# A change to a kernel

A Trainium2 kernel in raw Bass. Each change is traced through the code before it is run; then its result is given, and at the end why.

## The kernel

This version passes the check below. Lines that stand in the diff are not repeated here, as marked.

~~~python
# ... lines 1 to 41 stand in the diff
            return ctx.enter_context(nc.sbuf_tensor(name, shape, dt))
        def pb(name, shape, dt=fp32):
            return ctx.enter_context(nc.psum_tensor(name, shape, dt))
        def sem(name):
            return ctx.enter_context(nc.semaphore(name))
        ids_sb = sb("ids_sb", [P, T, FG], i32)
        pick_ids = sb("pick_ids", [V, FP, B], i32)
        pick_half = sb("pick_half", [V, 2, B], fp16)
        row_int = sb("row_int", [V, 2, CM], i32)
        row_no = sb("row_no", [V, 2, CM])
        table = sb("table", [V, 2, CM, D])
        parts = sb("parts", [V, 2, 3, CM, D], bf16)
        hot = sb("hot", [V, 2, CM, B], bf16)
# ... lines 55 to 61 stand in the diff
        w3_sb = sb("w3_sb", [P, N2])
        b1_sb = sb("b1_sb", [P, N1])
        b2_sb = sb("b2_sb", [P, N2])
        h1 = sb("h1", [P, N1, P])
        h2 = sb("h2", [P, N2, P])
        y_sb = sb("y_sb", [1, B])
        psT = pb("psT", [P, 2, 4, P])
# ... lines 69 to 75 stand in the diff
        pad_zero = sem("pad_zero")
        w1_in = sem("w1_in")
        w2_in = sem("w2_in")
# ... lines 79 to 85 stand in the diff
        half_ready = sem("half_ready")
        hot_ready = sem("hot_ready")
        high_ready = sem("high_ready")
        rest_ready = sem("rest_ready")
# ... lines 90 to 103 stand in the diff
        h1_dve = sem("h1_dve")
        h1_act = sem("h1_act")
        h2_dve = sem("h2_dve")
# ... lines 107 to 144 stand in the diff
            sp.dma_start(ids_sb[:, :, :], ids.rearrange("(t p) f -> p t f", p=P)).then_inc(ids_in, 16)
            for k in range(FP):
# ... lines 147 to 171 stand in the diff
        @block.gpsimd
        def _(pool):
            pool.memset(ident[:, :], 0.0).then_inc(ident_zero, 1)
            pool.wait_ge(ident_zero, 1)
            pool.affine_select(out=ident[:, :], in_=ident[:, :], compare_op=ALU.not_equal, fill=1.0, base=0,
                               pattern=[[-1, P]], channel_multiplier=1).then_inc(ident_ready, 1)
            pool.iota(row_int[:, 0, :], pattern=[[1, CM]], base=0, channel_multiplier=min(CH)).then_inc(row_int_ready, 1)
            pool.iota(row_int[:, 1, :], pattern=[[1, CM]], base=0, channel_multiplier=max(CH)).then_inc(row_int_ready, 1)
# ... lines 180 to 249 stand in the diff
                    for k in range(N1):
# ... lines 251 to 286 stand in the diff
                last.then_inc(hot_ready, 1)
            def split_rest(k):
                whole = table[:, k % 2, 0:CH[k], :]
                dve.wait_ge(high_ready, k + 1)
                dve.tensor_tensor(whole, whole, parts[:, k % 2, 0, 0:CH[k], :], ALU.subtract).then_inc(rest_ready, 1)
            def split_low(k):
# ... lines 293 to 389 stand in the diff
    from concourse.bass_utils import run_bass_kernel_spmd
# ... lines 391 to 417 stand in the diff
~~~

## The check

Each version is built for the chip and then run in the instruction-level simulator with its race detector on. The run must end, and the outputs must be finite and agree with the reference within bounds. A version can fail by a data race, a semaphore race, a deadlock, NaN or inf, wrong values, a read of memory that it has not written, or a refusal by the build. The simulator fills memory that was never written with NaN and refuses most reads of bytes that still belong to an earlier tile.

## Change 1, to the kernel above

~~~diff
--- before.py
+++ after.py
@@ -1,41 +1,42 @@
 import concourse.bass as bass
 from concourse import mybir
 from contextlib import ExitStack
-def dlrm_tower(nc, dense_rows, ids, picked_ids, tables, w1_rows, b1_cols, w2, b2_cols, w3_cols, out):
+def dlrm_tower(nc, dense_rows, ids, picked_ids, gathered_tables, picked_tables,
+               w1_chunks, b1_cols, w2, b2_cols, w3_cols, out):
     fp32 = mybir.dt.float32
+    bf16 = mybir.dt.bfloat16
+    fp16 = mybir.dt.float16
+    i32 = mybir.dt.int32
     ALU = mybir.AluOpType
     ACT = mybir.ActivationFunctionType
     P = 128
-    bf16 = mybir.dt.bfloat16
-    fp16 = mybir.dt.float16
-    i32 = mybir.dt.int32
     B, FG = ids.shape
     FP = picked_ids.shape[0]
     F = FG + FP
-    D = tables[0].shape[1]
+    D = gathered_tables[0].shape[1]
     T = B // P
     S = 4
     G = P // S
     Q = 32
-    SF = S * F
-    QUADS = [list(range(f, min(f + 4, FG))) for f in range(0, FG, 4)]
+    PLACE = list(range(FG - LATE)) + list(range(F - LATE, F))
+    ODD = (FG - LATE) % 4
+    QUADS = ([list(range(ODD))] if ODD else []) + [list(range(f, f + 4)) for f in range(ODD, FG, 4)]
     NQ = len(QUADS)
-    V = 125
-    CH = [tables[f].shape[0] // V for f in range(FG, F)]
-    CM = max(CH)
+    PICK_AT = FG - LATE
     GB = 4
     GU = 2 * GB
     U = G // GU
-    K = (F - 1) // 2
-    J = F + K
-    I = 9
-    NC = F // I
-    PAIRS = I * K
+    J = F - 1
+    W = (J - LATE) // 2
     DN = dense_rows.shape[0]
-    DENSE = [(0, P - PAIRS), (P - PAIRS, DN), (DN, DN)]
-    ROWS = [PAIRS + b - a for a, b in DENSE]
+    BLOCK_ROWS = [W * W, W * W, W * W, J * LATE]
+    ROWS = BLOCK_ROWS[:3] + [BLOCK_ROWS[3] + DN]
+    NC = len(ROWS)
     N1 = w2.shape[0] // P
     N2 = w2.shape[1] // P
+    V = 125
+    CH = [t.shape[0] // V for t in picked_tables]
+    CM = max(CH)
     ctx = ExitStack()
     with ctx:
         def sb(name, shape, dt=fp32):
@@ -55,7 +56,7 @@
         ident = sb("ident", [P, P])
         rows = sb("rows", [P, 2, FG, D])
         ET = sb("ET", [P, T, G, S, Q])
-        gram = sb("gram", [P, 2, F, G])
+        gram = sb("gram", [P, 2, J, G])
         zT = sb("zT", [P, T, NC, P])
         w1_sb = sb("w1_sb", [P, NC, N1 * P])
         w2_sb = sb("w2_sb", [P, N1, N2 * P])
@@ -69,7 +70,11 @@
         psG = pb("psG", [P, 2, 2, 512])
         psH = pb("psH", [P, 2, 4, P])
         psY = psH[0:1, 0, 3, :]
-        scratch = nc.dram_tensor("pairs_scratch", (T, P, J, G), fp32, kind="Internal").ap()
+        def h1_psum(t, n):
+            return psG[:, n // 2, n % 2, 0:P] if t == T - 1 else psH[:, n // 2, n % 2, :]
+        psP = psG[:, :, 0, :]
+        early = nc.dram_tensor("early_pairs", (T, 2, P, W * G), fp32, kind="Internal").ap()
+        late = nc.dram_tensor("late_pairs", (T, P, LATE * G), fp32, kind="Internal").ap()
         ids_in = sem("ids_in")
         ident_zero = sem("ident_zero")
         ident_ready = sem("ident_ready")
@@ -79,7 +84,7 @@
         small_in = sem("small_in")
         dense_in = sem("dense_in")
         gathered = [[sem(f"gathered_{t}_{q}") for q in range(NQ)] for t in range(T)]
-        pick_ids_in = sem("pick_ids_in")
+        pick_ids_in = [sem(f"pick_ids_in_{k}") for k in range(FP)]
         row_int_ready = sem("row_int_ready")
         row_no_ready = sem("row_no_ready")
         table_in = [sem(f"table_in_{k}") for k in range(FP)]
@@ -90,14 +95,17 @@
         middle_ready = sem("middle_ready")
         low_ready = sem("low_ready")
         filled = sem("filled")
+        picked = sem("picked")
+        picked_out = sem("picked_out")
         et_dve = sem("et_dve")
         et_act = sem("et_act")
         multiplied = sem("multiplied")
         gram_dve = sem("gram_dve")
         gram_act = sem("gram_act")
-        scratch_in = [sem(f"scratch_in_{t}") for t in range(T)]
-        z_in = [sem(f"z_in_{t}") for t in range(T)]
-        z_last_in = sem("z_last_in")
+        early_out = [sem(f"early_out_{t}") for t in range(T)]
+        late_out = [sem(f"late_out_{t}") for t in range(T)]
+        early_in = [sem(f"early_in_{t}") for t in range(T)]
+        late_in = [sem(f"late_in_{t}") for t in range(T)]
         l1_done = sem("l1_done")
         l2_done = sem("l2_done")
         l3_done = sem("l3_done")
@@ -107,38 +115,32 @@
         h2_act = sem("h2_act")
         y_ready = sem("y_ready")
         out_done = sem("out_done")
-        fills = []
-        for q in range(max(FP, NQ)):
-            fills += [("pick", k, None) for k in range(q, min(q + 1, FP))]
-            fills += [("quad", 0, x) for x in range(q, min(q + 1, NQ))]
-        FIRST = len(fills)
-        fills += [("quad", t, q) for t in range(1, T) for q in range(NQ)]
-        BY_DVE = [n >= FIRST and n % 2 == 0 for n in range(len(fills))]
+        BY_DVE = [n >= NQ and n % 2 == 0 for n in range(T * NQ)]
         def wait_copied(eng, n):
             if sum(BY_DVE[:n]):
                 eng.wait_ge(et_dve, sum(BY_DVE[:n]))
             if n - sum(BY_DVE[:n]):
                 eng.wait_ge(et_act, n - sum(BY_DVE[:n]))
-        def ring_views(n):
-            kind, t, q = fills[n]
-            if kind == "pick":
-                return (ET[:, :, :, :, FG + t],
-                        psT[:, n % 2, :, :].rearrange("d t (s g) -> d t g s", s=S))
-            fs = QUADS[q]
-            return (ET[:, t, :, :, fs[0]:fs[-1] + 1],
+        def quad_views(n):
+            fs = QUADS[n % NQ]
+            at = PLACE[fs[0]]
+            return (ET[:, n // NQ, :, :, at:at + len(fs)],
                     psT[:, n % 2, 0:len(fs), :].rearrange("d f (s g) -> d g s f", s=S))
-        def gram_view(t, u, s):
-            m = t * U + u
-            src = psG[Q * s:Q * (s + 1), m % 2, :, 0:GB * SF].rearrange(
-                "i b (g c) -> i b g c", c=SF)[:, :, :, F * s:F * (s + 1)]
-            dst = gram[Q * s:Q * (s + 1), t % 2, :, GU * u:GU * (u + 1)].rearrange(
-                "i j (b g) -> i b g j", b=2)
+        def units_of(t):
+            blocks = [(0, J)] if t < T - 1 else [(0, J - LATE)]
+            units = [(t, GU * u, GU, GB, a, b) for a, b in blocks for u in range(U)]
+            if t == T - 1:
+                units += [(t, G // 2 * h, G // 2, G // 2, J - LATE, J) for h in range(2)]
+            return units
+        UNITS = [u for t in range(T) for u in units_of(t)]
+        EARLY_UNITS = len(UNITS) - 2
+        def unit_views(m, s):
+            t, g, n, per_bank, a, b = UNITS[m]
+            w = b - a
+            src = psG[Q * s:Q * (s + 1), m % 2, 0:n // per_bank, 0:per_bank * S * w].rearrange(
+                "i b (g c) -> i b g c", c=S * w)[:, :, :, w * s:w * (s + 1)]
+            dst = gram[Q * s:Q * (s + 1), t % 2, a:b, g:g + n].rearrange("i j (b g) -> i b g j", g=per_bank)
             return dst, src
-        def read_pairs(eng, t, c, landed):
-            for s in range(S):
-                first = scratch[t, Q * s + I * c, I * c + 1:I * c + 2, :]
-                src = bass.AP(first.tensor, first.offset, [[(J + 1) * G, I], [G, K], [1, G]])
-                eng.dma_start(zT[0:PAIRS, t, c, G * s:G * (s + 1)], src).then_inc(landed, 16)
         block = ctx.enter_context(nc.Block())
         @block.sync
         def _(sp):
@@ -147,25 +149,48 @@
                 if k >= 2:
                     sp.wait_ge(low_ready, k - 1)
                 sp.dma_start(table[:, k % 2, 0:CH[k], :],
-                             tables[FG + k].rearrange("(p c) d -> p c d", c=CH[k])).then_inc(table_in[k], 16)
-            for c in range(NC):
-                sp.dma_start(w1_sb[0:ROWS[c], c, :], w1_rows[sum(ROWS[:c]):sum(ROWS[:c + 1]), :]).then_inc(w1_in, 16)
-            for c, (a, b) in enumerate(DENSE):
-                if b > a:
-                    sp.dma_start(zT[PAIRS:PAIRS + b - a, :, c, :],
-                                 dense_rows[a:b, :].rearrange("k (t p) -> k t p", p=P)).then_inc(dense_in, 16)
+                             picked_tables[k].rearrange("(p c) d -> p c d", c=CH[k])).then_inc(table_in[k], 16)
+            sp.dma_start(w1_sb[:, :, :], w1_chunks).then_inc(w1_in, 16)
+            sp.dma_start(zT[BLOCK_ROWS[3]:ROWS[3], :, 3, :],
+                         dense_rows.rearrange("k (t p) -> k t p", p=P)).then_inc(dense_in, 16)
             sp.dma_start(w2_sb[:, :, :], w2.rearrange("(k p) n -> p k n", p=P)).then_inc(w2_in, 16)
             sp.dma_start(b1_sb[:, :], b1_cols).then_inc(small_in, 16)
             sp.dma_start(b2_sb[:, :], b2_cols).then_inc(small_in, 16)
             sp.dma_start(w3_sb[:, :], w3_cols).then_inc(small_in, 16)
-            for t in range(T):
+            def write_early(t):
+                sp.dma_start(early[t].rearrange("b p c -> p b c"),
+                             gram[:, t % 2, 0:2 * W, :].rearrange("p (b j) g -> p b (j g)", b=2)
+                             ).then_inc(early_out[t], 16)
+            def write_late(t):
+                sp.dma_start(late[t], gram[:, t % 2, 2 * W:J, :].rearrange("p j g -> p (j g)")
+                             ).then_inc(late_out[t], 16)
+            def read_rows(t, c, block, i0, ni, w, landed):
+                src = block.rearrange("(s i) (j g) -> s i j g", s=S, g=G)[:, i0:i0 + ni, :, :].rearrange(
+                    "s i j g -> (i j) s g")
+                sp.dma_start(zT[0:ni * w, t, c, :].rearrange("r (s g) -> r s g", s=S), src).then_inc(landed, 16)
+            def read_early(t):
+                sp.wait_ge(early_out[t], 16)
+                read_rows(t, 0, early[t, 0], 0, W, W, early_in[t])
+                read_rows(t, 1, early[t, 1], 0, W, W, early_in[t])
+                read_rows(t, 2, early[t, 1], W, W, W, early_in[t])
+            def read_late(t):
+                sp.wait_ge(late_out[t], 16)
+                read_rows(t, 3, late[t], 0, J, LATE, late_in[t])
+            for t in range(T - 1):
                 sp.wait_ge(gram_dve, U * (t + 1))
                 sp.wait_ge(gram_act, U * (t + 1))
-                sp.dma_start(scratch[t, :, 0:F, :], gram[:, t % 2, :, :]).then_inc(scratch_in[t], 16)
-                sp.dma_start(scratch[t, :, F:J, :], gram[:, t % 2, 0:K, :]).then_inc(scratch_in[t], 16)
-                sp.wait_ge(scratch_in[t], 32)
-                for c in range(NC - 1 if t == T - 1 else NC):
-                    read_pairs(sp, t, c, z_in[t])
+                write_early(t)
+                write_late(t)
+                read_early(t)
+                read_late(t)
+            sp.wait_ge(gram_dve, EARLY_UNITS)
+            sp.wait_ge(gram_act, EARLY_UNITS)
+            write_early(T - 1)
+            read_early(T - 1)
+            sp.wait_ge(gram_dve, len(UNITS))
+            sp.wait_ge(gram_act, len(UNITS))
+            write_late(T - 1)
+            read_late(T - 1)
             sp.wait_ge(y_ready, T)
             sp.dma_start(out.rearrange("b o -> o b"), y_sb[:, :]).then_inc(out_done, 16)
             sp.wait_ge(out_done, 16)
@@ -180,70 +205,79 @@
             pool.wait_ge(ids_in, 16)
             for t in range(T):
                 if t >= 2:
-                    pool.wait_ge(filled, fills.index(("quad", t - 2, NQ - 1)) + 1)
+                    pool.wait_ge(filled, NQ * (t - 1))
                 for q in range(NQ):
                     for f in QUADS[q]:
                         pool.indirect_dma_start(
-                            out=rows[:, t % 2, f, :], out_offset=None, in_=tables[f],
+                            out=rows[:, t % 2, f, :], out_offset=None, in_=gathered_tables[f],
                             in_offset=bass.IndirectOffsetOnAxis(ap=ids_sb[:, t, f:f + 1], axis=0),
                         ).then_inc(gathered[t][q], 16)
-            pool.wait_ge(scratch_in[T - 1], 32)
-            read_pairs(pool, T - 1, NC - 1, z_last_in)
         @block.tensor
         def _(pe):
             def transposes(n):
-                _, t, q = fills[n]
+                t, q = divmod(n, NQ)
                 pe.wait_ge(gathered[t][q], 16 * len(QUADS[q]))
                 if n >= 2:
                     wait_copied(pe, n - 1)
                 for x, f in enumerate(QUADS[q]):
                     last = pe.transpose(psT[:, n % 2, x, :], rows[:, t % 2, f, :], ident[:, :])
                 last.then_inc(filled, 1)
-            def pick(n):
-                k = fills[n][1]
-                if n >= 2:
-                    wait_copied(pe, n - 1)
+            def pick(k):
+                if k >= 2:
+                    pe.wait_ge(picked_out, k - 1)
                 pe.wait_ge(hot_ready, k + 1)
                 for x, ready in enumerate((high_ready, middle_ready, low_ready)):
                     pe.wait_ge(ready, k + 1)
                     for c in range(CH[k]):
-                        last = pe.matmul(psT[:, n % 2, :, :].rearrange("d t p -> d (t p)"),
-                                         parts[:, k % 2, x, c, :], hot[:, k % 2, c, :],
+                        last = pe.matmul(psP[:, k % 2, :], parts[:, k % 2, x, c, :], hot[:, k % 2, c, :],
                                          start=x == 0 and c == 0, stop=x == 2 and c == CH[k] - 1)
-                last.then_inc(filled, 1)
-            def products(t):
-                wait_copied(pe, FIRST + NQ * t)
-                for u in range(U):
-                    m = t * U + u
-                    if m >= 2:
-                        pe.wait_ge(gram_dve, m - 1)
-                        pe.wait_ge(gram_act, m - 1)
-                    for x in range(GU):
-                        group = ET[:, t, GU * u + x, :, :]
-                        o = psG[:, m % 2, x // GB, SF * (x % GB):SF * (x % GB + 1)]
-                        last = pe.matmul(o, group.rearrange("d s f -> d (s f)"), group[:, :, 0:F], start=True, stop=True)
-                    last.then_inc(multiplied, 1)
-            def mlp(t):
-                if t < T - 1:
-                    pe.wait_ge(z_in[t], 16 * NC * S)
-                else:
-                    pe.wait_ge(z_in[t], 16 * (NC - 1) * S)
-                    pe.wait_ge(z_last_in, 16 * S)
+                last.then_inc(picked, 1)
+            def product_unit(m):
+                t, g, n, per_bank, a, b = UNITS[m]
+                if m >= 2:
+                    pe.wait_ge(gram_dve, m - 1)
+                    pe.wait_ge(gram_act, m - 1)
+                w = S * (b - a)
+                for x in range(n):
+                    group = ET[:, t, g + x, :, :]
+                    o = psG[:, m % 2, x // per_bank, w * (x % per_bank):w * (x % per_bank + 1)]
+                    last = pe.matmul(o, group.rearrange("d s f -> d (s f)"), group[:, :, a + 1:b + 1],
+                                     start=True, stop=True)
+                last.then_inc(multiplied, 1)
+            def layer1(t):
+                last_tile = t == T - 1
+                pe.wait_ge(early_in[t], 48)
                 if t == 0:
-                    pe.wait_ge(w1_in, 16 * NC)
-                    pe.wait_ge(dense_in, 32)
+                    pe.wait_ge(w1_in, 16)
+                    pe.wait_ge(dense_in, 16)
+                elif last_tile:
+                    pe.wait_ge(gram_dve, len(UNITS))
+                    pe.wait_ge(gram_act, len(UNITS))
                 else:
                     pe.wait_ge(y_ready, t)
                     pe.wait_ge(h2_act, t)
-                for n in range(N1):
-                    for c in range(NC):
-                        last = pe.matmul(psH[:, n // 2, n % 2, :], w1_sb[0:ROWS[c], c, P * n:P * (n + 1)],
-                                         zT[0:ROWS[c], t, c, :], start=c == 0, stop=c == NC - 1)
-                    if n % 2 == 1:
-                        last.then_inc(l1_done, 1)
+                def chunk(n, c):
+                    return pe.matmul(h1_psum(t, n), w1_sb[0:ROWS[c], c, P * n:P * (n + 1)], zT[0:ROWS[c], t, c, :],
+                                     start=c == 0, stop=c == NC - 1)
+                if last_tile:
+                    for n in range(N1):
+                        for c in range(NC - 1):
+                            chunk(n, c)
+                    pe.wait_ge(late_in[t], 16)
+                    for n in range(N1):
+                        last = chunk(n, NC - 1)
+                        if n % 2 == 1:
+                            last.then_inc(l1_done, 1)
+                else:
+                    pe.wait_ge(late_in[t], 16)
+                    for n in range(N1):
+                        for c in range(NC):
+                            last = chunk(n, c)
+                        if n % 2 == 1:
+                            last.then_inc(l1_done, 1)
+            def layer2(t):
                 if t == 0:
                     pe.wait_ge(w2_in, 16)
-                    pe.wait_ge(small_in, 48)
                 pe.wait_ge(h1_dve, 2 * (t + 1))
                 pe.wait_ge(h1_act, 2 * (t + 1))
                 for n in range(N2):
@@ -251,36 +285,64 @@
                         last = pe.matmul(psH[:, n, 2, :], w2_sb[:, k, P * n:P * (n + 1)], h1[:, k, :],
                                          start=k == 0, stop=k == N1 - 1)
                     last.then_inc(l2_done, 1)
+            def layer3(t):
+                if t == 0:
+                    pe.wait_ge(small_in, 48)
                 pe.wait_ge(h2_dve, t + 1)
                 pe.wait_ge(h2_act, t + 1)
                 for k in range(N2):
                     last = pe.matmul(psY, w3_sb[:, k:k + 1], h2[:, k, :], start=k == 0, stop=k == N2 - 1)
                 last.then_inc(l3_done, 1)
             pe.wait_ge(ident_ready, 1)
-            pe.wait_ge(pad_zero, 1)
-            for n in range(FIRST):
-                if fills[n][0] == "pick":
-                    pick(n)
+            pe.wait_ge(pad_zero, 2)
+            for x in range(max(FP, NQ)):
+                if x < FP:
+                    pick(x)
+                if x < NQ:
+                    transposes(x)
+            wait_copied(pe, NQ)
+            pe.wait_ge(picked_out, FP)
+            for u in range(U):
+                product_unit(u)
+            for t in range(1, T):
+                last_tile = t == T - 1
+                for q in range(NQ - 1):
+                    transposes(NQ * t + q)
+                    if not last_tile:
+                        for at, layer in LAYER_AT:
+                            if at == q:
+                                (layer1, layer2, layer3)[layer](t - 1)
+                if not last_tile:
+                    transposes(NQ * (t + 1) - 1)
+                    wait_copied(pe, NQ * (t + 1))
+                    for u in range(U):
+                        product_unit(U * t + u)
                 else:
-                    transposes(n)
-            products(0)
-            for t in range(1, T):
-                for q in range(NQ):
-                    transposes(FIRST + NQ * (t - 1) + q)
-                products(t)
-                mlp(t - 1)
-            mlp(T - 1)
+                    wait_copied(pe, NQ * (t + 1) - 1)
+                    for m in range(U * t, EARLY_UNITS):
+                        product_unit(m)
+                    transposes(NQ * (t + 1) - 1)
+                    wait_copied(pe, NQ * (t + 1))
+                    for m in range(EARLY_UNITS, len(UNITS)):
+                        product_unit(m)
+                    for t_of in (t - 1, t):
+                        layer1(t_of)
+                        layer2(t_of)
+                        layer3(t_of)
         @block.vector
         def _(dve):
-            def ring_copy(n):
+            def quad_copy(n):
                 if BY_DVE[n]:
                     dve.wait_ge(filled, n + 1)
-                    dve.tensor_copy(*ring_views(n)).then_inc(et_dve, 1)
+                    if n == T * NQ - 1:
+                        dve.wait_ge(multiplied, EARLY_UNITS)
+                    dve.tensor_copy(*quad_views(n)).then_inc(et_dve, 1)
             def make_hot(k):
-                if k >= 2:
-                    dve.wait_ge(filled, fills.index(("pick", k - 2, None)) + 1)
+                dve.wait_ge(pick_ids_in[k], 16)
                 dve.tensor_copy(pick_half[:, k % 2, :], pick_ids[:, k, :]).then_inc(half_ready, 1)
                 dve.wait_ge(half_ready, k + 1)
+                if k >= 2:
+                    dve.wait_ge(picked, k - 1)
                 for c in range(CH[k]):
                     no = row_no[:, int(CH[k] != min(CH)), c:c + 1]
                     last = dve.tensor_scalar(hot[:, k % 2, c, :], pick_half[:, k % 2, :], no, None, ALU.is_equal)
@@ -293,97 +355,148 @@
                 dve.wait_ge(middle_ready, k + 1)
                 dve.tensor_tensor(parts[:, k % 2, 2, 0:CH[k], :], table[:, k % 2, 0:CH[k], :],
                                   parts[:, k % 2, 1, 0:CH[k], :], ALU.subtract).then_inc(low_ready, 1)
-            def gram_copies(t):
+            def unit_copies(m):
+                t = UNITS[m][0]
                 if t >= 2:
-                    dve.wait_ge(scratch_in[t - 2], 32)
-                for u in range(U):
-                    dve.wait_ge(multiplied, t * U + u + 1)
-                    dve.tensor_copy(*gram_view(t, u, 0))
-                    dve.tensor_copy(*gram_view(t, u, 1)).then_inc(gram_dve, 1)
-            def relus(t):
+                    dve.wait_ge(early_out[t - 2], 16)
+                    dve.wait_ge(late_out[t - 2], 16)
+                dve.wait_ge(multiplied, m + 1)
+                dve.tensor_copy(*unit_views(m, 0))
+                dve.tensor_copy(*unit_views(m, 1)).then_inc(gram_dve, 1)
+            def relu1(t):
                 dve.wait_ge(l1_done, 2 * t + 1)
                 for n in range(2):
-                    dve.tensor_scalar(h1[:, n, :], psH[:, 0, n, :], b1_sb[:, n:n + 1], 0.0, ALU.add, ALU.max
+                    dve.tensor_scalar(h1[:, n, :], h1_psum(t, n), b1_sb[:, n:n + 1], 0.0, ALU.add, ALU.max
                                       ).then_inc(h1_dve, 1)
+            def relu2(t):
                 dve.wait_ge(l2_done, N2 * t + 1)
                 dve.tensor_scalar(h2[:, 0, :], psH[:, 0, 2, :], b2_sb[:, 0:1], 0.0, ALU.add, ALU.max
                                   ).then_inc(h2_dve, 1)
+            def take_y(t):
                 dve.wait_ge(l3_done, t + 1)
                 dve.tensor_copy(y_sb[:, P * t:P * (t + 1)], psY).then_inc(y_ready, 1)
-            dve.memset(ET[:, :, :, :, F:Q].rearrange("d t g s f -> d (t g s) f"), 0.0).then_inc(pad_zero, 1)
             dve.wait_ge(row_int_ready, 2)
             dve.tensor_copy(row_no[:, :, :], row_int[:, :, :]).then_inc(row_no_ready, 1)
+            dve.memset(ET[:, :, :, :, F:Q].rearrange("d t g s f -> d (t g s) f"), 0.0).then_inc(pad_zero, 1)
+            dve.memset(ET[:, T - 1, :, :, F - LATE:F], 0.0).then_inc(pad_zero, 1)
             dve.wait_ge(row_no_ready, 1)
-            dve.wait_ge(pick_ids_in, 16)
             for k in range(FP):
                 make_hot(k)
                 split_rest(k)
                 split_low(k)
             dve.wait_ge(small_in, 48)
-            gram_copies(0)
+            for m in range(U):
+                unit_copies(m)
             for t in range(1, T):
-                for q in range(NQ):
-                    ring_copy(FIRST + NQ * (t - 1) + q)
-                gram_copies(t)
-                relus(t - 1)
-            relus(T - 1)
+                last_tile = t == T - 1
+                for q in range(NQ - 1):
+                    quad_copy(NQ * t + q)
+                    if not last_tile:
+                        for at, layer in LAYER_AT:
+                            if at == q:
+                                (relu1, relu2, take_y)[layer](t - 1)
+                if not last_tile:
+                    quad_copy(NQ * (t + 1) - 1)
+                    for u in range(U):
+                        unit_copies(U * t + u)
+                else:
+                    for m in range(U * t, EARLY_UNITS):
+                        unit_copies(m)
+                    quad_copy(NQ * (t + 1) - 1)
+                    for m in range(EARLY_UNITS, len(UNITS)):
+                        unit_copies(m)
+                    for t_of in (t - 1, t):
+                        relu1(t_of)
+                        relu2(t_of)
+                        take_y(t_of)
         @block.scalar
         def _(act):
-            def ring_copy(n):
+            def quad_copy(n):
                 if not BY_DVE[n]:
                     act.wait_ge(filled, n + 1)
-                    act.copy(*ring_views(n)).then_inc(et_act, 1)
+                    if n == T * NQ - 1:
+                        act.wait_ge(multiplied, EARLY_UNITS)
+                    act.copy(*quad_views(n)).then_inc(et_act, 1)
+            def pick_copy(k):
+                act.wait_ge(picked, k + 1)
+                act.copy(ET[:, :, :, :, PICK_AT + k], psP[:, k % 2, :].rearrange("d (t s g) -> d t g s", t=T, s=S)
+                         ).then_inc(picked_out, 1)
             def split(k):
                 whole = table[:, k % 2, 0:CH[k], :]
                 act.wait_ge(table_in[k], 16)
                 if k >= 2:
-                    act.wait_ge(filled, fills.index(("pick", k - 2, None)) + 1)
+                    act.wait_ge(picked, k - 1)
                 act.copy(parts[:, k % 2, 0, 0:CH[k], :], whole).then_inc(high_ready, 1)
                 act.wait_ge(rest_ready, k + 1)
                 act.copy(parts[:, k % 2, 1, 0:CH[k], :], whole).then_inc(middle_ready, 1)
-            def gram_copies(t):
+            def unit_copies(m):
+                t = UNITS[m][0]
                 if t >= 2:
-                    act.wait_ge(scratch_in[t - 2], 32)
-                for u in range(U):
-                    act.wait_ge(multiplied, t * U + u + 1)
-                    act.copy(*gram_view(t, u, 2))
-                    act.copy(*gram_view(t, u, 3)).then_inc(gram_act, 1)
-            def relus(t):
+                    act.wait_ge(early_out[t - 2], 16)
+                    act.wait_ge(late_out[t - 2], 16)
+                act.wait_ge(multiplied, m + 1)
+                act.copy(*unit_views(m, 2))
+                act.copy(*unit_views(m, 3)).then_inc(gram_act, 1)
+            def relu1(t):
                 act.wait_ge(l1_done, 2 * t + 2)
                 for n in range(2, 4):
-                    act.activation(h1[:, n, :], psH[:, 1, n - 2, :], ACT.Relu, bias=b1_sb[:, n:n + 1]
-                                   ).then_inc(h1_act, 1)
+                    act.activation(h1[:, n, :], h1_psum(t, n), ACT.Relu, bias=b1_sb[:, n:n + 1]).then_inc(h1_act, 1)
+            def relu2(t):
                 act.wait_ge(l2_done, N2 * (t + 1))
                 act.activation(h2[:, 1, :], psH[:, 1, 2, :], ACT.Relu, bias=b2_sb[:, 1:2]).then_inc(h2_act, 1)
-            act.dma_start(pick_ids[:, :, :], picked_ids.partition_broadcast(V)).then_inc(pick_ids_in, 16)
+            for k in range(FP):
+                act.dma_start(pick_ids[:, k, :], picked_ids[k].partition_broadcast(V)).then_inc(pick_ids_in[k], 16)
             split(0)
-            for n in range(FIRST):
-                if fills[n][0] == "pick" and fills[n][1] + 1 < FP:
-                    split(fills[n][1] + 1)
-                ring_copy(n)
+            for x in range(max(FP, NQ)):
+                if x + 1 < FP:
+                    split(x + 1)
+                if x < FP:
+                    pick_copy(x)
+                if x < NQ:
+                    quad_copy(x)
             act.wait_ge(small_in, 48)
-            gram_copies(0)
+            for m in range(U):
+                unit_copies(m)
             for t in range(1, T):
-                for q in range(NQ):
-                    ring_copy(FIRST + NQ * (t - 1) + q)
-                gram_copies(t)
-                relus(t - 1)
-            relus(T - 1)
-def pair_rows(features, n_dense):
-    n_features = len(features)
-    half, each = (n_features - 1) // 2, n_features // 3
-    base = n_features * (n_features - 1) // 2
-    order, dense = [], 0
-    for c in range(3):
-        for i in range(each * c, each * (c + 1)):
-            for k in range(1, half + 1):
-                a, b = sorted((features[i], features[(i + k) % n_features]))
-                order.append(a * n_features - a * (a + 1) // 2 + b - a - 1)
-        more = min(n_dense - dense, 128 - each * half)
-        order += [base + dense + x for x in range(more)]
-        dense += more
-    return order
-PICKED = 6
+                last_tile = t == T - 1
+                for q in range(NQ - 1):
+                    quad_copy(NQ * t + q)
+                    if not last_tile:
+                        for at, layer in LAYER_AT:
+                            if at == q and layer < 2:
+                                (relu1, relu2)[layer](t - 1)
+                if not last_tile:
+                    quad_copy(NQ * (t + 1) - 1)
+                    for u in range(U):
+                        unit_copies(U * t + u)
+                else:
+                    for m in range(U * t, EARLY_UNITS):
+                        unit_copies(m)
+                    quad_copy(NQ * (t + 1) - 1)
+                    for m in range(EARLY_UNITS, len(UNITS)):
+                        unit_copies(m)
+                    for t_of in (t - 1, t):
+                        relu1(t_of)
+                        relu2(t_of)
+def feature_order(sizes, picked):
+    by_size = sorted(range(len(sizes)), key=lambda f: (-sizes[f], f))
+    gather, pick = by_size[:-picked], by_size[-picked:]
+    return gather, pick, gather[:-LATE] + pick + gather[-LATE:]
+def chunk_rows(features, n_dense):
+    n = len(features)
+    w = (n - 1 - LATE) // 2
+    def pair(i, j):
+        a, b = sorted((features[i], features[j]))
+        return a * n - a * (a + 1) // 2 + b - a - 1 if i < j else -1
+    chunks = [[pair(i, j) for i in range(w) for j in range(1, w + 1)],
+              [pair(i, j) for i in range(w) for j in range(w + 1, 2 * w + 1)],
+              [pair(i, j) for i in range(w, 2 * w) for j in range(w + 1, 2 * w + 1)],
+              [pair(i, j) for i in range(n - 1) for j in range(n - LATE, n)]]
+    chunks[3] += [n * (n - 1) // 2 + x for x in range(n_dense)]
+    return [c + [-1] * (128 - len(c)) for c in chunks]
+LATE = 4
+PICKED = 7
+LAYER_AT = [(1, 0), (2, 1), (3, 2)]
 def kernel(**inputs):
     import numpy as np
     import concourse.bacc as bacc
@@ -391,27 +504,32 @@
     def columns(v):
         return np.ascontiguousarray(np.asarray(v).reshape(-1, 128).T)
     ids = np.asarray(inputs["ids"])
-    by_size = sorted(range(ids.shape[1]), key=lambda f: (-inputs[f"tbl_{f}"].shape[0], f))
-    gathered, picked = by_size[:-PICKED], by_size[-PICKED:]
-    features = gathered + picked
     n_dense = inputs["dense_ctx"].shape[1]
+    gather, pick, order = feature_order([inputs[f"tbl_{f}"].shape[0] for f in range(ids.shape[1])], PICKED)
+    w1 = np.asarray(inputs["W_top1"])
+    w1_chunks = np.zeros((128, 4, w1.shape[1]), w1.dtype)
+    for c, chunk in enumerate(chunk_rows(order, n_dense)):
+        for p, row in enumerate(chunk):
+            if row >= 0:
+                w1_chunks[p, c] = w1[row]
     arrays = {
         "in_dense": np.ascontiguousarray(np.asarray(inputs["dense_ctx"]).T),
-        "in_ids": np.ascontiguousarray(ids[:, gathered]),
-        "in_picked_ids": np.ascontiguousarray(ids[:, picked].T),
-        "in_w1": np.ascontiguousarray(np.asarray(inputs["W_top1"])[pair_rows(features, n_dense)]),
+        "in_ids": np.ascontiguousarray(ids[:, gather]),
+        "in_picked_ids": np.ascontiguousarray(ids[:, pick].T),
+        "in_w1": w1_chunks,
         "in_b1": columns(inputs["b_top1"]),
         "in_w2": np.ascontiguousarray(inputs["W_top2"]),
         "in_b2": columns(inputs["b_top2"]),
         "in_w3": columns(inputs["W_top3"]),
     }
-    for f in features:
+    for f in order:
         arrays[f"in_tbl_{f}"] = np.ascontiguousarray(inputs[f"tbl_{f}"])
     nc = bacc.Bacc("TRN2", target_bir_lowering=False, num_devices=1)
     aps = {name: nc.dram_tensor(name, a.shape, mybir.dt.from_np(a.dtype), kind="ExternalInput").ap()
            for name, a in arrays.items()}
     out = nc.dram_tensor("out_y", (ids.shape[0], 1), mybir.dt.float32, kind="ExternalOutput").ap()
     dlrm_tower(nc, aps["in_dense"], aps["in_ids"], aps["in_picked_ids"],
-               [aps[f"in_tbl_{f}"] for f in features], aps["in_w1"], aps["in_b1"], aps["in_w2"], aps["in_b2"], aps["in_w3"], out)
+               [aps[f"in_tbl_{f}"] for f in gather], [aps[f"in_tbl_{f}"] for f in pick],
+               aps["in_w1"], aps["in_b1"], aps["in_w2"], aps["in_b2"], aps["in_w3"], out)
     r = run_bass_kernel_spmd(nc, [arrays], core_ids=[0])
     return r.results[0]["out_y"]
~~~

### Trace

1. The diff, hunk by hunk.
 - Header: pick inputs split into `gathered_tables` and `picked_tables`; new `PLACE`, `ODD`, `QUADS`, `PICK_AT`, `J`, `W`, `ROWS`, `NC`.
 - Buffers: `gram` becomes [P,2,J,G]; `zT` and `w1_sb` follow `NC`. `h1_psum` and `psP` are views of `psG`/`psH`; DRAM tensors `early` and `late` replace `scratch`.
 - Semaphores: `pick_ids_in` per table; new `picked`, `picked_out`, `early_out`, `late_out`, `early_in`, `late_in`.
 - `fills` goes; `UNITS`, `unit_views`, `quad_views` arrive.
 - SP: one w1 load, one dense load, block writes and reads. Pool: no final read.
 - PE, DVE, ACT: picks through `psP`, MLP layers interleaved by `LAYER_AT`, the last tile split early/late, a second ET memset.
 - Host: `feature_order`, `chunk_rows`, `PICKED = 7`.

2. Numbers. The old pick writes `d (t p)` over 4×128 columns, so B=512, T=4. `F // 9` chunks of 9 features with three chunks give F=27. Then FG=20, FP=7, J=26, W=11, G=32, U=4. `PLACE` is 0..15 then 23..26; `ODD` is 0; five quads, the last at 23..26; picks fill 16..22. Every column 0..26 gets its feature from one writer, and 27..31 is the pad. `ROWS` is 121,121,121,104+DN; DN is not printed, but up to 24 fits.

3. Are all pairs covered once? Column j of `gram` is feature j+1, because the moving operand is `group[:, :, a + 1:b + 1]`. Chunk 0 is i 0..10 with features 1..11, chunk 1 is i 0..10 with 12..22, chunk 2 is i 11..21 with 12..22, chunk 3 is i 0..25 with 23..26. The omitted blocks, i 11..21 with 1..11 and i 22..25 with 1..22, hold no i<j. Non-pairs get weight zero through -1. `chunk_rows` uses the same i-major order as `(i j)`, and `order` matches `PLACE`. Closed.

4. The DRAM views. `early[t,b]` has row length 11·32=352, and `(i j)` merges stride 352 with 11 steps of 32: uniform. `late` has 128 = 4·32: also uniform. For chunk 2, i 11..21 lies inside 32. The destination is [121,4,32], the source (121) s g. `write_early` matches p,2,352. Each read follows `sp.wait_ge(early_out[t], 16)` or `late_out`, a full count, which the Trainium skill's DMA page requires before a dependent DMA. Three reads make 48, as PE waits.

5. Unit sizes. Normal: 4·4·26=416 columns of a bank. Last tile, early: 4·4·22=352. Late: 16·16=256 in one bank, with `n // per_bank` = 1. `UNITS` has 12+4+2=18 entries, `EARLY_UNITS` 16. Each engine increments once per unit, so SP's waits of 4, 8, 12, 16, 18 are all reachable.

6. Do early units of tile 3 read unwritten ET at 23..26? Their stationary operand is all 32 columns. `dve.memset(ET[:, T - 1, :, :, F - LATE:F], 0.0)` fills it and PE waits `pad_zero` 2. The later overwrite is quad copy n=19, on ACT since 19 is odd; it waits `filled` 20 and `multiplied` 16. So the WAR is ordered. The zeroed features only spoil `gram` rows 23..26 of columns 0..21, which no early chunk reads.

7. `psP` is banks 0 and 2 of `psG`. Pick k≥2 waits `picked_out` k-1, so the copy of k-2 is done; ACT may read one bank while PE writes the other. Product unit 0 reuses bank 0 after `picked_out, FP`. `pick` accumulates one group per bank, all 512 columns. Closed.

8. Pick staging. Hot buffer k waits `picked, k - 1` before its first write; ACT's `parts` writes wait the same. `pick_half` is now rewritten before that wait. Could the previous reader, `make_hot(k-2)`, be unfinished? DVE has since waited `middle_ready` k, which ACT posts after `rest_ready` k, itself a later DVE instruction. Ordered. The tensor_scalar reads wait `half_ready` k+1.

9. Deadlock in the pick phase. ACT x=1 runs split(2): needs `picked` 1, from PE pick(0), needing hot 1 and low 1. It also needs `rest_ready` 3, where DVE waits `picked` 1. PE pick(2) needs `picked_out` 1, posted by ACT at x=0, and transposes(2) needs one quad copy, also x=0. At x=5,6 quads are absent on both sides. No cycle.

10. Tile 1 trip. Copies 6 and 8 are DVE's, 5, 7 and 9 ACT's. PE: transposes 5,6, layer1(0), 7, layer2(0), 8, layer3(0), 9. DVE and ACT follow the same `at == q` places after their quad copy. transposes(7) needs copies 0..5, which ACT makes before relu1. SP supplies `early_in[0]` from units 0..3 already copied. Counts agree: `l1_done` two, `l2_done` two, `h1_*` two per tile. Rows reuse waits `filled` 5 at t=2, tile 0's five quads.

11. Tile 3. wait_copied(19) needs 7 on DVE (6..18 even) and 12 on ACT; both precede the unit copies in program order. Then units 12..15, transposes(19), units 16,17. SP reads `gram` columns 0..21 while late copies write 22..25: disjoint. Slot reuse waits both `early_out[1]` and `late_out[1]`.

12. Layer 1 of tile 3 leaves four accumulation groups open. The Trainium skill's PSUM page says a second `first_mm` in one bank clears the other's bits. Here `psG[:, n // 2, n % 2, 0:P]` gives each n its own bank, and PE waits all 18 gram copies first. DVE reads banks 0,1 after `l1_done` while PE writes 2,3. Closed.

13. Tile 3 layer1 omits `y_ready`. psY of tile 2 lies in psH; layer2(3) writes psH only after `h1_dve` 8, and those relus follow take_y(2) on DVE's FIFO. h2_act for tile 2 was awaited in layer3(2). Closed.

14. Bias and weights: DVE and ACT wait `small_in` 48 before any relu; PE waits it in layer3(0), `w2_in` in layer2(0). w1 is now a [128,4,·] load of matching shape. `picked_ids[k].partition_broadcast(V)` gives [125,512] against `pick_ids[:, k, :]`.

15. Left open: the seventh picked table's size is not printed. `row_no` supports only two chunk counts, fp16 ids are exact only for small tables, and rows must divide by 125. Nothing printed contradicts this.

16. Forecast: a pass. The riskiest access is the late overwrite of ET columns 23..26, closed by `act.wait_ge(multiplied, EARLY_UNITS)`, with the split layer 1 accumulation next, closed by the one-bank-per-n view. The remaining doubt is the seventh table's size.

Verdict before the run: it passes the check (chance of passing: 87 in 100).

### Result

The version passed the check.

## Why change 1 passed

A near version read memory that it had not written, or went out of bounds:

~~~text
RuntimeError: Attempt to read data for sbuf tensor ET (id: 16) accessed memory that's partially uninitialized
~~~

From that version to this one:

~~~diff
--- before.py
+++ after.py
@@ -295,5 +295,5 @@
                 last.then_inc(l3_done, 1)
             pe.wait_ge(ident_ready, 1)
-            pe.wait_ge(pad_zero, 1)
+            pe.wait_ge(pad_zero, 2)
             for x in range(max(FP, NQ)):
                 if x < FP:
@@ -335,4 +335,6 @@
                 if BY_DVE[n]:
                     dve.wait_ge(filled, n + 1)
+                    if n == T * NQ - 1:
+                        dve.wait_ge(multiplied, EARLY_UNITS)
                     dve.tensor_copy(*quad_views(n)).then_inc(et_dve, 1)
             def make_hot(k):
@@ -377,4 +379,5 @@
             dve.tensor_copy(row_no[:, :, :], row_int[:, :, :]).then_inc(row_no_ready, 1)
             dve.memset(ET[:, :, :, :, F:Q].rearrange("d t g s f -> d (t g s) f"), 0.0).then_inc(pad_zero, 1)
+            dve.memset(ET[:, T - 1, :, :, F - LATE:F], 0.0).then_inc(pad_zero, 1)
             dve.wait_ge(row_no_ready, 1)
             for k in range(FP):
@@ -412,4 +415,6 @@
                 if not BY_DVE[n]:
                     act.wait_ge(filled, n + 1)
+                    if n == T * NQ - 1:
+                        act.wait_ge(multiplied, EARLY_UNITS)
                     act.copy(*quad_views(n)).then_inc(et_act, 1)
             def pick_copy(k):
~~~

The weak point is tile 3. Its units 12 to 15 run before quad 19 is transposed, yet `group.rearrange("d s f -> d (s f)")` takes all 32 columns of each sample as the stationary operand, 23..26 included. Nothing has copied features there yet. `dve.memset(ET[:, T - 1, :, :, F - LATE:F], 0.0).then_inc(pad_zero, 1)` fills them, and `pe.wait_ge(pad_zero, 2)` makes PE wait for both memsets.

The near version lacks that memset and waits for 1. Its message names `ET` as "partially uninitialized". The message does not name the reading instruction; likely it is a matmul of unit 12. The rule comes from the check and the message: an operand of `pe.matmul` must be written in full, even where its products are unused.

The zeros do no harm: they affect `gram` rows 23..26 of columns 0..21, while early chunks read rows up to 21. The late units compute columns 22..25 after ACT's copy 19. That copy waits for `filled` 20 and `multiplied` 16. PE issues transposes(19) after those units, so `filled` 20 already points the same way; the `multiplied` wait states it directly. The DVE twin never runs, since 19 is odd.

The trace in hindsight. The forecast was right. Step 6 decided it: it asked whether early units read unwritten `ET` at 23..26 and named the memset and `pad_zero` 2, the very lines whose absence the near version's message shows. Step 16 ranks the overwrite of those columns first; the fault that a run showed is the earlier read, which step 6 had closed.

The counts hold on recount: 18 units, 16 early, 7 and 12 copies before quad 19, 104 late rows.

Step 15 rested on table sizes that are not printed, and step 2 on DN fitting within 24; the pass settles both for these inputs in the simulator. A run on a chip: not run.

To carry over. When a matmul is moved ahead of the copy that fills part of its operand, check that every column the operand spans is written first and that the reader waits for that write, even if those products are discarded.
